# A change to a kernel

A Trainium2 kernel in raw Bass for eight cores. Each change is traced through the code before it is run; then its result is given, and at the end why.

## The inputs

From the reference program:

~~~python
kernel_name = 'mk_recurrent_d1_jaxref_1024_73f9ab'
def setup_inputs(seed: int = 0):
    np.random.seed(seed)
    _w = jnp.asarray
    def _L0_attn_setup():
        import jax, jax.numpy as jnp
        import numpy as np
        BS, L, D, N = (4, 2048, 1024, 16)
        key = jax.random.key(seed)
        ks = jax.random.split(key, 8)
        s = 1.0 / np.sqrt(D)
        x = jax.random.normal(ks[0], (BS, L, D), dtype=jnp.float32)
        W1 = jax.random.uniform(ks[1], (D, D), jnp.float32, -s, s)
        b1 = jax.random.uniform(ks[2], (D,), jnp.float32, -s, s)
        W2 = jax.random.uniform(ks[3], (D, N), jnp.float32, -s, s)
        b2 = jax.random.uniform(ks[4], (N,), jnp.float32, -s, s)
        W3 = jax.random.uniform(ks[5], (D, N), jnp.float32, -s, s)
        b3 = jax.random.uniform(ks[6], (N,), jnp.float32, -s, s)
        A = jax.random.normal(ks[7], (D, N), jnp.float32) * np.sqrt(2.0 / (D + N))
        return {'x': x, 'W1': W1, 'b1': b1, 'W2': W2, 'b2': b2, 'W3': W3, 'b3': b3, 'A': A}
    _L0_attn_in = _L0_attn_setup()
    def _L0_ffn_setup():
        import jax, jax.numpy as jnp
        import numpy as np
        IN_FEATURES = 1024
        ACT_BITS = 4
        def _hadamard(size: int) -> np.ndarray:
            h = np.array([[1.0]], dtype=np.float64)
            while h.shape[0] < size:
                h = np.block([[h, h], [h, -h]])
            return (h / np.sqrt(size)).astype(np.float32)
        def _quantize_activations(x, bits=ACT_BITS):
            pos = 2 ** (bits - 1) - 1
            neg = 2 ** (bits - 1)
            scale = jnp.clip(jnp.max(jnp.abs(jax.lax.stop_gradient(x)), axis=-1, keepdims=True), 1e-05) / pos
            q = jnp.clip(jnp.round(x / scale), -neg, pos) * scale
            return x + jax.lax.stop_gradient(q - x)
        def _ternary_quantize_ste(w):
            scale = jnp.clip(jnp.mean(jnp.abs(jax.lax.stop_gradient(w)), axis=1, keepdims=True), 1e-05)
            n = w / scale
            tern = jnp.where(n > 0.5, 1.0, jnp.where(n < -0.5, -1.0, 0.0))
            q = tern * scale
            return w + jax.lax.stop_gradient(q - w)
        key = jax.random.key(seed)
        k1, k2 = jax.random.split(key)
        x = jax.random.normal(k1, (8, 8192, IN_FEATURES), dtype=jnp.float32)
        bound = 1.0 / np.sqrt(IN_FEATURES)
        weight = jax.random.uniform(k2, (1024, IN_FEATURES), dtype=jnp.float32, minval=-bound, maxval=bound)
        return {'x': x, 'weight': weight}
    _L0_ffn_in = _L0_ffn_setup()
    _d = {
        "L0_attn_x": _L0_attn_in["x"],
        "L0_attn_W1": _L0_attn_in["W1"],
        "L0_attn_b1": _L0_attn_in["b1"],
        "L0_attn_W2": _L0_attn_in["W2"],
        "L0_attn_b2": _L0_attn_in["b2"],
        "L0_attn_W3": _L0_attn_in["W3"],
        "L0_attn_b3": _L0_attn_in["b3"],
        "L0_attn_A": _L0_attn_in["A"],
        "L0_ffn_weight": _L0_ffn_in["weight"],
    }
    _x0 = _d["L0_attn_x"]
    _d["L0_attn_x"] = jax.random.normal(jax.random.fold_in(jax.random.key(seed), 1), (2, 16384, 1024), dtype=_x0.dtype)
    del _x0
    return _d
~~~

## The kernel

This version passes the check below.

~~~python
import numpy as np
import ml_dtypes
from contextlib import ExitStack
import concourse.bass as bass
import concourse.mybir as mybir
from concourse.bass_utils import run_bass_kernel_spmd
F32 = mybir.dt.float32
BF16 = mybir.dt.bfloat16
F16 = mybir.dt.float16
AF = mybir.ActivationFunctionType
ALU = mybir.AluOpType
AX = mybir.AxisListType
NCORES = 8
DM = 1024
TPC = 32768 // NCORES
NT = TPC // 128
KC = 8
F = 4
LAG = 3
NX = 14
NXN = F + 3
NXT = F + 2
NQT = F + LAG + 1
NQD = 5
NP = 4
NS = 8
D_TAIL = NT - 2
T0 = 4
GROUPS = ((0, 1, 2), (3, 4, 5), (6, 7))
def _hadamard256_packed():
    h = np.array([[1.0]], dtype=np.float64)
    while h.shape[0] < 256:
        h = np.block([[h, h], [h, -h]])
    h = (h / 32.0).astype(np.float32)
    packed = h.reshape(2, 128, 256).transpose(1, 0, 2).reshape(128, 512)
    return np.ascontiguousarray(np.concatenate([packed, np.eye(128)], axis=1)).astype(np.float16)
def build_nc(nt=NT):
    nc = bass.Bass("TRN2", target_bir_lowering=False)
    x_hbm = nc.dram_tensor("x", [nt * 128, DM], F32, kind="ExternalInput").ap()
    w1_hbm = nc.dram_tensor("w1", [DM, DM], F32, kind="ExternalInput").ap()
    w23_hbm = nc.dram_tensor("w23", [DM, 32], F32, kind="ExternalInput").ap()
    b1_hbm = nc.dram_tensor("b1r", [1, DM], F32, kind="ExternalInput").ap()
    b23_hbm = nc.dram_tensor("b23r", [1, 32], F32, kind="ExternalInput").ap()
    wf_hbm = nc.dram_tensor("wf", [DM, DM], F32, kind="ExternalInput").ap()
    h_hbm = nc.dram_tensor("hpk", [128, 640], F16, kind="ExternalInput").ap()
    out_hbm = nc.dram_tensor("out", [nt * 128, DM], F32, kind="ExternalOutput").ap()
    with ExitStack() as es:
        S = lambda n, sh, dt: es.enter_context(nc.sbuf_tensor(n, sh, dt))
        SEM = lambda n: es.enter_context(nc.semaphore(n))
        W1c = [S(f"W1c{i}", [128, DM], BF16) for i in range(KC)]
        ternT = S("ternT", [128, KC * DM], BF16)
        Hs = S("Hs", [128, 640], F16)
        W23s = S("W23s", [128, KC * 32], BF16)
        w1r = S("w1r", [128, DM], BF16)
        w23r = S("w23r", [128, 32], BF16)
        c160 = S("c160", [128, 1], F32)
        ceps = S("ceps", [128, 1], F32)
        tgt = [S(f"tgt{i}", [128, DM], BF16) for i in range(2)]
        tlt = [S(f"tlt{i}", [128, DM], BF16) for i in range(2)]
        absum = [S(f"absum{i}", [128, 1], F32) for i in range(KC)]
        sw = [S(f"sw{i}", [128, 1], F32) for i in range(KC)]
        nsw = [S(f"nsw{i}", [128, 1], F32) for i in range(KC)]
        swh = [S(f"swh{i}", [128, 1], F32) for i in range(KC)]
        nswh = [S(f"nswh{i}", [128, 1], F32) for i in range(KC)]
        xb = [S(f"xb{i}", [128, DM], F32) for i in range(NX)]
        st6 = [S(f"st6_{i}", [128, 12], F32) for i in range(2)]
        mv = [S(f"mv{i}", [128, 2], F32) for i in range(4)]
        lnv = [S(f"lnv{i}", [128, 1], F32) for i in range(2)]
        rs = [S(f"rs{i}", [128, 1], F32) for i in range(4)]
        nm = [S(f"nm{i}", [128, 1], F32) for i in range(4)]
        xn = [S(f"xn{i}", [128, DM], F16) for i in range(NXN)]
        xnT = [S(f"xnT{i}", [128, DM], F16) for i in range(NXT)]
        uv = S("uv", [128, DM], F16)
        wq = [S(f"wq{i}", [128, DM], F16) for i in range(2)]
        mx = S("mx", [128, 1], F32)
        nsa = [S(f"nsa{i}", [128, 1], F32) for i in range(NS)]
        ninv = [S(f"ninv{i}", [128, 1], F32) for i in range(2)]
        cw = S("cw", [128, 16], F32)
        bc = S("bc", [128, 16], F32)
        dot = [S(f"dot{i}", [128, 1], F32) for i in range(2)]
        ncc = [S(f"ncc{i}", [128, 1], F32) for i in range(NS)]
        xqm = [S(f"xqm{i}", [128, DM], BF16) for i in range(2)]
        xqb = [S(f"xqb{i}", [128, DM], BF16) for i in range(2)]
        xqT = [S(f"xqT{i}", [128, DM], BF16) for i in range(NQT)]
        ez = S("ez", [128, DM], F32)
        delta = [S(f"delta{i}", [128, DM], F16) for i in range(2)]
        qd = [S(f"qd{i}", [128, DM], F16) for i in range(NQD)]
        eo = S("eo", [128, DM], F32)
        lo = S("lo", [128, DM], F32)
        sg = [S(f"sg{i}", [128, DM], F16) for i in range(2)]
        p = [S(f"p{i}", [128, DM], F32) for i in range(NP)]
        wfst = [p[0], p[1], p[2], p[3], eo, lo, xb[NX - 2], xb[NX - 1]]
        psZ = es.enter_context(nc.psum_tensor("psZ", [128, DM], F32))
        psH = es.enter_context(nc.psum_tensor("psH", [128, DM], F32))
        psO = [es.enter_context(nc.psum_tensor(f"psO{i}", [128, DM], F32)) for i in range(2)]
        sHS = SEM("sHS"); sW23 = SEM("sW23"); sB1 = SEM("sB1"); sB23 = SEM("sB23"); sR1 = SEM("sR1"); sR23 = SEM("sR23")
        sW1 = [SEM(f"sW1_{i}") for i in range(KC)]
        sWF = [SEM(f"sWF_{i}") for i in range(KC)]
        sX = [SEM(f"sX_{i}") for i in range(NX)]
        sXNT = [SEM(f"sXNT_{i}") for i in range(NXT)]
        sXQT = [SEM(f"sXQT_{i}") for i in range(NQT)]
        sST = [SEM(f"sST_{i}") for i in range(NP)]
        sSE = [SEM(f"sSE_{i}") for i in range(nt - D_TAIL)]
        pZ = SEM("pZ"); pO = SEM("pO"); pB = SEM("pB"); pH = SEM("pH"); pT = SEM("pT"); pX = SEM("pX")
        aXN = SEM("aXN"); aLV = SEM("aLV"); aRS = SEM("aRS"); aEZ = SEM("aEZ"); aLZ = SEM("aLZ")
        aRD = SEM("aRD"); aEO = SEM("aEO"); aLO = SEM("aLO"); aSG = SEM("aSG"); aAB = SEM("aAB"); aTE = SEM("aTE"); aXT = SEM("aXT")
        vK = SEM("vK"); vSR1 = SEM("vSR1"); vSR23 = SEM("vSR23"); vON = SEM("vON"); vCW = SEM("vCW"); vDOT = SEM("vDOT"); vU = SEM("vU"); vW = SEM("vW"); vP = SEM("vP")
        vQ = SEM("vQ"); vQS = SEM("vQS"); vMX = SEM("vMX"); vNS = SEM("vNS"); vNI = SEM("vNI"); vNC = SEM("vNC")
        vST = SEM("vST"); vMV = SEM("vMV"); vNM = SEM("vNM"); vSH = SEM("vSH"); vD = SEM("vD")
        vSW = SEM("vSW"); vSWH = SEM("vSWH"); vTG = SEM("vTG")
        gD = SEM("gD")
        W23s3 = W23s[:].rearrange("p (c n) -> p c n", c=KC)
        ternT3 = ternT[:].rearrange("p (c n) -> p c n", c=KC)
        T3 = lambda b: b[:].rearrange("p (c n) -> p c n", c=KC)
        def wait_xnt(eng, t):
            if t < T0:
                eng.wait_ge(aXT, t + 1)
            else:
                eng.wait_ge(sXNT[t % NXT], 16 * len([u for u in range(T0, t + 1) if u % NXT == t % NXT]))
        block = es.enter_context(nc.Block())
        @block.sync
        def _(sp):
            for c in range(-F - 5, nt):
                t = c + F - 1
                if 0 <= t < nt:
                    sp.wait_ge(vSH, t + 1)
                    if t >= NQT:
                        sp.wait_ge(pO, t - NQT + 1)
                    sp.dma_start(out=T3(xqT[t % NQT]), in_=T3(xqb[t % 2]),
                                 transpose=True).then_inc(sXQT[t % NQT], 16)
                t = c + F + 1
                if T0 <= t < nt:
                    sp.wait_ge(aXN, t + 1)
                    if t >= NXT:
                        sp.wait_ge(pZ, t - NXT + 1)
                    sp.dma_start(out=T3(xnT[t % NXT]), in_=T3(xn[t % NXN]),
                                 transpose=True).then_inc(sXNT[t % NXT], 16)
                t = c + F + 5
                if 0 <= t < nt:
                    if t >= NX:
                        sp.wait_ge(gD, t - NX + 1)
                    elif t >= NX - 2:
                        sp.wait_ge(vTG, 2 * KC)
                    sp.dma_start(out=xb[t % NX][:], in_=x_hbm[t * 128:(t + 1) * 128, :]).then_inc(sX[t % NX], 16)
                    if t == 0:
                        sp.dma_start(out=Hs[:], in_=h_hbm[:]).then_inc(sHS, 16)
            for t in range(D_TAIL, nt):
                sp.wait_ge(vD, t - D_TAIL + 1)
                sp.dma_start(out=out_hbm[t * 128:(t + 1) * 128, :],
                             in_=p[t % NP][:]).then_inc(sSE[t - D_TAIL], 16)
            for s in sSE:
                sp.wait_ge(s, 16)
        @block.tensor
        def _(pe):
            def z1(t):
                xT = xnT[t % NXT]
                wait_xnt(pe, t)
                if t == 0:
                    pe.wait_ge(vDOT, 1)
                    for ic in range(KC):
                        if ic == 0:
                            pe.wait_ge(sB1, 16)
                        else:
                            pe.wait_ge(vSR1, ic + 1)
                        for h in range(2):
                            last = pe.matmul(psZ[:, h * 512:(h + 1) * 512], xT[:, ic * 128:(ic + 1) * 128],
                                             W1c[ic][:, h * 512:(h + 1) * 512], start=(ic == 0), stop=(ic == KC - 1))
                    last.then_inc(pZ, 1)
                    return
                for h in range(2):
                    if h == 1:
                        pe.wait_ge(vDOT, t + 1)
                    for ic in range(KC):
                        last = pe.matmul(psZ[:, h * 512:(h + 1) * 512], xT[:, ic * 128:(ic + 1) * 128],
                                         W1c[ic][:, h * 512:(h + 1) * 512], start=(ic == 0), stop=(ic == KC - 1))
                last.then_inc(pZ, 1)
            def o3(t, h):
                o = psO[t % 2]
                if h == 0:
                    if t == 0:
                        pe.wait_ge(aTE, KC)
                    pe.wait_ge(sXQT[t % NQT], 16 * (t // NQT + 1))
                    if t >= 2:
                        pe.wait_ge(vP, t - 1)
                for ic in range(KC):
                    last = pe.matmul(o[:, h * 512:(h + 1) * 512], xqT[t % NQT][:, ic * 128:(ic + 1) * 128],
                                     ternT[:, ic * DM + h * 512:ic * DM + (h + 1) * 512],
                                     start=(ic == 0), stop=(ic == KC - 1))
                if h == 1:
                    last.then_inc(pO, 1)
            def bcm(t):
                wait_xnt(pe, t)
                pe.wait_ge(vON, t + 1)
                if t == 0:
                    pe.wait_ge(sB23, 16)
                else:
                    pe.wait_ge(aEZ, t)
                for ic in range(KC):
                    last = pe.matmul(psZ[:, 512:544], xnT[t % NXT][:, ic * 128:(ic + 1) * 128],
                                     W23s[:, ic * 32:(ic + 1) * 32], start=(ic == 0), stop=(ic == KC - 1))
                last.then_inc(pB, 1)
            def xh(t):
                pe.wait_ge(vW, t + 1)
                if t >= 1:
                    pe.wait_ge(aRD, t)
                for a in range(4):
                    for k in range(2):
                        last = pe.matmul(psH[:, a * 256:(a + 1) * 256],
                                         wq[t % 2][:, (2 * a + k) * 128:(2 * a + k + 1) * 128],
                                         Hs[:, k * 256:(k + 1) * 256], start=(k == 0), stop=(k == 1))
                last.then_inc(pH, 1)
            def turn(oc):
                pe.wait_ge(vTG, 2 * oc + 2)
                if oc >= 2:
                    pe.wait_ge(aTE, oc - 1)
                elif oc == 0:
                    pe.wait_ge(aXT, T0)
                for ic in range(KC):
                    sl = slice(ic * 128, (ic + 1) * 128)
                    pe.matmul(psO[oc % 2][:, sl], tgt[oc % 2][:, sl], Hs[:, 512:640], start=True, stop=False)
                    last = pe.matmul(psO[oc % 2][:, sl], tlt[oc % 2][:, sl], Hs[:, 512:640], start=False, stop=True)
                last.then_inc(pT, 1)
            def turn_x(t):
                pe.wait_ge(aXN, t + 1)
                if t == 0:
                    pe.wait_ge(sHS, 16)
                if t >= 2:
                    pe.wait_ge(aXT, t - 1)
                for ic in range(KC):
                    sl = slice(ic * 128, (ic + 1) * 128)
                    last = pe.matmul(psO[t % 2][:, sl], xn[t % NXN][:, sl], Hs[:, 512:640], start=True, stop=True)
                last.then_inc(pX, 1)
            for c in range(-F - 1, nt + LAG):
                if 0 <= c + F + 1 < T0:
                    turn_x(c + F + 1)
                if 0 <= c < nt:
                    z1(c)
                if 0 <= c - LAG < nt:
                    o3(c - LAG, 0)
                if 0 <= c + 1 < nt:
                    bcm(c + 1)
                if 0 <= c - LAG < nt:
                    o3(c - LAG, 1)
                if 0 <= c + F < nt:
                    xh(c + F)
                if 0 <= c < len(GROUPS):
                    for oc in GROUPS[c]:
                        turn(oc)
        @block.scalar
        def _(ac):
            ac.preload_act_table_set("natural_log_exp_and_others")
            for c in range(-F - 2, nt + LAG):
                t = c + F - 1
                if 0 <= t < nt:
                    ac.wait_ge(vNI, t + 1)
                    if t >= 2:
                        ac.wait_ge(vSH, t - 1)
                    ac.activation(xqm[t % 2][:], psH[:], AF.Identity, scale=ninv[t % 2][:],
                                  bias=c160[:]).then_inc(aRD, 1)
                t = c
                if 0 <= t < nt:
                    ac.wait_ge(pZ, t + 1)
                    ac.activation(ez[:], psZ[:], AF.Exp).then_inc(aEZ, 1)
                    ac.wait_ge(aEZ, t + 1)
                    if t >= 2:
                        ac.wait_ge(vQ, t - 1)
                    ac.activation(delta[t % 2][:], ez[:], AF.Ln, bias=1.0).then_inc(aLZ, 1)
                t = c + F + 1
                if 0 <= t < nt:
                    ac.wait_ge(vNM, t + 1)
                    if t >= NXN:
                        ac.wait_ge(vQ, t - NXN + 1)
                    ac.activation(xn[t % NXN][:], xb[t % NX][:], AF.Identity,
                                  bias=nm[t % 4][:], scale=rs[t % 4][:]).then_inc(aXN, 1)
                if 0 <= t < T0:
                    ac.wait_ge(pX, t + 1)
                    ac.activation(xnT[t % NXT][:], psO[t % 2][:], AF.Copy).then_inc(aXT, 1)
                t = c + F + 2
                if 0 <= t < nt:
                    if t == 0:
                        ac.wait_ge(vK, 2)
                    ac.wait_ge(vMV, t + 1)
                    ac.activation(lnv[t % 2][:], mv[t % 4][:, 1:2], AF.Ln, bias=ceps[:]).then_inc(aLV, 1)
                    ac.wait_ge(aLV, t + 1)
                    ac.activation(rs[t % 4][:], lnv[t % 2][:], AF.Exp, scale=-0.5).then_inc(aRS, 1)
                t = c - LAG
                if 0 <= t < nt:
                    ac.wait_ge(pO, t + 1)
                    ac.activation(eo[:], psO[t % 2][:], AF.Exp, scale=nsa[t % NS][:]).then_inc(aEO, 1)
                    ac.wait_ge(aEO, t + 1)
                    ac.activation(lo[:], eo[:], AF.Ln, bias=1.0).then_inc(aLO, 1)
                    ac.wait_ge(aLO, t + 1)
                    if t >= 2:
                        ac.wait_ge(vQS, t - 1)
                    ac.activation(sg[t % 2][:], lo[:], AF.Exp, scale=-1.0).then_inc(aSG, 1)
                if 0 <= c < len(GROUPS):
                    for oc in GROUPS[c]:
                        ac.wait_ge(sWF[oc], 16)
                        if oc >= 2:
                            ac.wait_ge(aAB, oc - 1)
                        ac.activation(sg[oc % 2][:], wfst[oc][:], AF.Abs, accum_out=absum[oc][:]).then_inc(aAB, 1)
                    for oc in GROUPS[c]:
                        ac.wait_ge(pT, oc + 1)
                        ac.activation(ternT3[:, :, oc * 128:(oc + 1) * 128], T3(psO[oc % 2]),
                                      AF.Copy).then_inc(aTE, 1)
        @block.vector
        def _(dv):
            dv.memset(c160[:], 160.0).then_inc(vK, 1)
            dv.memset(ceps[:], 1e-5).then_inc(vK, 1)
            def stats(t, half):
                if half == 0:
                    dv.wait_ge(sX[t % NX], 16 * (t // NX + 1))
                dv.bn_stats(st6[t % 2][:, 6 * half:6 * half + 6],
                            xb[t % NX][:, 512 * half:512 * half + 512]).then_inc(vST, 1)
            def aggr(t):
                dv.wait_ge(vST, 2 * t + 2)
                dv.bn_aggr(mv[t % 4][:], st6[t % 2][:]).then_inc(vMV, 1)
            def negmean(t):
                dv.wait_ge(aRS, t + 1)
                dv.tensor_scalar(nm[t % 4][:], mv[t % 4][:, 0:1], rs[t % 4][:], -1.0,
                                 ALU.mult, ALU.mult).then_inc(vNM, 1)
            def stage1(t):
                xT = xnT[t % NXT]
                wait_xnt(dv, t)
                dv.tensor_tensor(uv[:, 0:512], xT[:, 0:512], xT[:, 512:DM], ALU.add).then_inc(vU, 1)
                dv.tensor_tensor(uv[:, 512:DM], xT[:, 0:512], xT[:, 512:DM], ALU.subtract).then_inc(vU, 1)
            def stage2(t):
                u3 = uv[:].rearrange("p (a b n) -> p a b n", a=2, b=2)
                w3 = wq[t % 2][:].rearrange("p (a b n) -> p a b n", a=2, b=2)
                dv.wait_ge(vU, 2 * t + 2)
                if t >= 2:
                    dv.wait_ge(pH, t - 1)
                dv.tensor_tensor(w3[:, :, 0, :], u3[:, :, 0, :], u3[:, :, 1, :], ALU.add)
                dv.tensor_tensor(w3[:, :, 1, :], u3[:, :, 0, :], u3[:, :, 1, :], ALU.subtract).then_inc(vW, 1)
                dv.memset(xnT[t % NXT][0:1, 0:128], 1.0).then_inc(vON, 1)
            def less_row0(ic):
                if ic == 0:
                    dv.wait_ge(sR1, 16)
                dv.wait_ge(sW1[ic], 16)
                dv.tensor_tensor(W1c[ic][:], W1c[ic][:], w1r[:], ALU.subtract).then_inc(vSR1, 1)
            def prep(oc):
                w = wfst[oc]
                dv.wait_ge(aAB, oc + 1)
                dv.tensor_scalar(sw[oc][:], absum[oc][:], 1.0 / DM, 1e-5, ALU.mult, ALU.max).then_inc(vSW, 1)
                dv.wait_ge(vSW, oc + 1)
                dv.tensor_single_scalar(swh[oc][:], sw[oc][:], 0.5, ALU.mult).then_inc(vSWH, 1)
                dv.tensor_single_scalar(nswh[oc][:], sw[oc][:], -0.5, ALU.mult).then_inc(vSWH, 1)
                dv.tensor_single_scalar(nsw[oc][:], sw[oc][:], -1.0, ALU.mult).then_inc(vSWH, 1)
                dv.wait_ge(vSWH, 3 * oc + 3)
                if oc >= 2:
                    dv.wait_ge(pT, oc - 1)
                dv.tensor_scalar(tgt[oc % 2][:], w[:], swh[oc][:], sw[oc][:], ALU.is_gt, ALU.mult).then_inc(vTG, 1)
                dv.tensor_scalar(tlt[oc % 2][:], w[:], nswh[oc][:], nsw[oc][:], ALU.is_lt, ALU.mult).then_inc(vTG, 1)
            for c in range(-F - 3, nt + LAG + 1):
                t = c
                if 0 <= t < nt:
                    dv.wait_ge(pB, t + 1)
                    dv.tensor_copy(cw[:], psZ[:, 528:544]).then_inc(vCW, 1)
                    dv.wait_ge(vCW, t + 1)
                    dv.scalar_tensor_tensor(bc[:], psZ[:, 512:528], 1.0, cw[:], ALU.mult, ALU.mult,
                                            accum_out=dot[t % 2][:]).then_inc(vDOT, 1)
                t = c + F - 1
                if 0 <= t < nt:
                    dv.wait_ge(pH, t + 1)
                    dv.tensor_reduce(mx[:], psH[:], AX.X, ALU.max, apply_absolute_value=True).then_inc(vMX, 1)
                    dv.wait_ge(vMX, t + 1)
                    dv.tensor_scalar(nsa[t % NS][:], mx[:], 1e-5, -1.0 / 7.0, ALU.max, ALU.mult).then_inc(vNS, 1)
                    dv.wait_ge(vNS, t + 1)
                    dv.reciprocal(ninv[t % 2][:], nsa[t % NS][:]).then_inc(vNI, 1)
                t = c + F
                if 0 <= t < nt:
                    stage1(t)
                    stage2(t)
                t = c - 1
                if 0 <= t < nt:
                    dv.wait_ge(aLZ, t + 1)
                    dv.tensor_tensor(qd[t % NQD][:], xn[t % NXN][:], delta[t % 2][:], ALU.mult).then_inc(vQ, 1)
                t = c - 1 - LAG
                if 0 <= t < nt:
                    dv.wait_ge(aSG, t + 1)
                    dv.wait_ge(vQ, t + 1)
                    dv.tensor_tensor(qd[t % NQD][:], qd[t % NQD][:], sg[t % 2][:], ALU.mult).then_inc(vQS, 1)
                t = c + F - 1
                if 0 <= t < nt:
                    dv.wait_ge(aRD, t + 1)
                    if t >= 2:
                        dv.wait_ge(sXQT[(t - 2) % NQT], 16 * ((t - 2) // NQT + 1))
                    dv.tensor_scalar(xqb[t % 2][:], xqm[t % 2][:], -160.0, -1.0, ALU.add, ALU.mult).then_inc(vSH, 1)
                t = c - 1 - LAG
                if 0 <= t < nt:
                    dv.wait_ge(vQS, t + 1)
                    dv.wait_ge(vNC, t + 1)
                    if t >= NP:
                        dv.wait_ge(sST[t % NP], 16 * (t // NP))
                    dv.scalar_tensor_tensor(p[t % NP][:], psO[t % 2][:], ncc[t % NS][:], qd[t % NQD][:],
                                            ALU.mult, ALU.mult).then_inc(vP, 1)
                    if t >= D_TAIL:
                        dv.wait_ge(vP, t + 1)
                        dv.tensor_tensor(p[t % NP][:], xb[t % NX][:], p[t % NP][:], ALU.subtract).then_inc(vD, 1)
                t = c + F + 3
                if 0 <= t < nt:
                    stats(t, 0)
                    stats(t, 1)
                t = c
                if 0 <= t < nt:
                    dv.wait_ge(vDOT, t + 1)
                    dv.tensor_scalar(ncc[t % NS][:], dot[t % 2][:], nsa[t % NS][:], None,
                                     ALU.mult).then_inc(vNC, 1)
                if 0 <= c + F + 3 < nt:
                    aggr(c + F + 3)
                if 0 <= c + F + 2 < nt:
                    negmean(c + F + 2)
                if c == -3:
                    dv.wait_ge(sW23, 16)
                    dv.wait_ge(sR23, 16)
                    dv.tensor_tensor(W23s3, W23s3, w23r[:].unsqueeze(1).broadcast_to([128, KC, 32]),
                                     ALU.subtract).then_inc(vSR23, 1)
                    less_row0(0)
                if c == -2:
                    for ic in range(1, 4):
                        less_row0(ic)
                if c == -1:
                    for ic in range(4, KC):
                        less_row0(ic)
                if 0 <= c < len(GROUPS):
                    for oc in GROUPS[c]:
                        prep(oc)
        @block.gpsimd
        def _(g):
            g.dma_start(out=W23s3, in_=w23_hbm.rearrange("(c p) n -> p c n", p=128)).then_inc(sW23, 16)
            g.dma_start(out=w23r[:], in_=w23_hbm[0:1, :].broadcast_to([128, 32])).then_inc(sR23, 16)
            g.dma_start(out=w1r[:], in_=w1_hbm[0:1, :].broadcast_to([128, DM])).then_inc(sR1, 16)
            g.wait_ge(sX[1], 16)
            for ic in range(KC):
                g.dma_start(out=W1c[ic][:], in_=w1_hbm[ic * 128:(ic + 1) * 128, :]).then_inc(sW1[ic], 16)
            g.wait_ge(vSR23, 1)
            g.dma_start(out=W23s[0:1, 0:32], in_=b23_hbm[:]).then_inc(sB23, 16)
            g.wait_ge(vSR1, 1)
            g.dma_start(out=W1c[0][0:1, :], in_=b1_hbm[:]).then_inc(sB1, 16)
            for oc in range(KC):
                if oc >= 2:
                    g.wait_ge(pH, oc // 2 + 2)
                g.dma_start(out=wfst[oc][:], in_=wf_hbm[oc * 128:(oc + 1) * 128, :]).then_inc(sWF[oc], 16)
            for t in range(D_TAIL):
                g.wait_ge(vP, t + 1)
                g.tensor_tensor(p[t % NP][:], xb[t % NX][:], p[t % NP][:], ALU.subtract).then_inc(gD, 1)
                g.wait_ge(gD, t + 1)
                g.dma_start(out=out_hbm[t * 128:(t + 1) * 128, :], in_=p[t % NP][:]).then_inc(sST[t % NP], 16)
            for s in range(NP):
                g.wait_ge(sST[s], 16 * len(range(s, D_TAIL, NP)))
    return nc
_CACHE = {}
def kernel(L0_attn_x, L0_attn_W1, L0_attn_b1, L0_attn_W2, L0_attn_b2,
           L0_attn_W3, L0_attn_b3, L0_attn_A, L0_ffn_weight):
    del L0_attn_A
    x = np.ascontiguousarray(np.asarray(L0_attn_x, dtype=np.float32).reshape(32768, DM))
    W1 = np.ascontiguousarray(np.asarray(L0_attn_W1, dtype=np.float32))
    W23 = np.ascontiguousarray(np.concatenate(
        [np.asarray(L0_attn_W2, dtype=np.float32), np.asarray(L0_attn_W3, dtype=np.float32)], axis=1))
    b1r = np.ascontiguousarray(np.asarray(L0_attn_b1, dtype=np.float32).reshape(1, DM))
    b23r = np.ascontiguousarray(np.concatenate(
        [np.asarray(L0_attn_b2, dtype=np.float32), np.asarray(L0_attn_b3, dtype=np.float32)]).reshape(1, 32))
    wf = np.ascontiguousarray(np.asarray(L0_ffn_weight, dtype=np.float32))
    if "nc" not in _CACHE:
        _CACHE["nc"] = build_nc()
        _CACHE["hpk"] = _hadamard256_packed()
    nc = _CACHE["nc"]
    common = dict(w1=W1, w23=W23, b1r=b1r, b23r=b23r, wf=wf, hpk=_CACHE["hpk"])
    in_maps = [dict(common, x=np.ascontiguousarray(x[i * TPC:(i + 1) * TPC])) for i in range(NCORES)]
    res = run_bass_kernel_spmd(nc, in_maps, core_ids=list(range(NCORES)))
    out = np.concatenate([np.asarray(r["out"]) for r in res.results], axis=0)
    return out.reshape(2, 16384, DM)
~~~

## The check

Each version is built for the chip and then run in the instruction-level simulator with its race detector on. The run must end, and the outputs must be finite and agree with the reference within bounds. A version can fail by a data race, a semaphore race, a deadlock, NaN or inf, wrong values, a read of memory that it has not written, or a refusal by the build. The simulator fills memory that was never written with NaN and refuses most reads of bytes that still belong to an earlier tile. The race detector takes semaphore waits and drains, with what follows from them, as order. Queue order serves between TensorE's matmuls and transposes, except in the row-tile case below; on another engine it does not order a compute instruction's write after an earlier compute instruction's read, whatever the distance. It also counts as data races, when nothing orders them, two engines on one PSUM bank and 32-partition quadrant, reads included; two matmuls from different row tiles of one tiling mode into one bank and quadrant; and two Pool instructions in which different Q7 cores both read or both write the same 16 partitions, the cores being counted from each operand's start partition. A wait on an engine's compute instruction covers its earlier compute instructions. Most reads of SBUF or PSUM bytes last written under another tensor's name are refused, padding included.

## Change 1, to the kernel above

~~~diff
--- before.py
+++ after.py
@@ -15,18 +15,19 @@
 TPC = 32768 // NCORES
 NT = TPC // 128
 KC = 8
-F = 4
-LAG = 3
-NX = 14
+F = 3
+LAG = 2
+NX = 12
 NXN = F + 3
 NXT = F + 2
 NQT = F + LAG + 1
-NQD = 5
+NQD = 4
 NP = 4
 NS = 8
 D_TAIL = NT - 2
-T0 = 4
-GROUPS = ((0, 1, 2), (3, 4, 5), (6, 7))
+TX = 5
+TQ = 3
+GROUPS = ((0, 1, 2, 3), (4, 5, 6, 7))
 def _hadamard256_packed():
     h = np.array([[1.0]], dtype=np.float64)
     while h.shape[0] < 256:
@@ -57,11 +58,12 @@
         ceps = S("ceps", [128, 1], F32)
         tgt = [S(f"tgt{i}", [128, DM], BF16) for i in range(2)]
         tlt = [S(f"tlt{i}", [128, DM], BF16) for i in range(2)]
-        absum = [S(f"absum{i}", [128, 1], F32) for i in range(KC)]
-        sw = [S(f"sw{i}", [128, 1], F32) for i in range(KC)]
-        nsw = [S(f"nsw{i}", [128, 1], F32) for i in range(KC)]
-        swh = [S(f"swh{i}", [128, 1], F32) for i in range(KC)]
-        nswh = [S(f"nswh{i}", [128, 1], F32) for i in range(KC)]
+        absum = S("absum", [128, KC], F32)
+        sw = S("sw", [128, KC], F32)
+        nsw = S("nsw", [128, KC], F32)
+        swh = S("swh", [128, KC], F32)
+        nswh = S("nswh", [128, KC], F32)
+        wfx = [S(f"wfx{i}", [128, DM], F32) for i in range(2)]
         xb = [S(f"xb{i}", [128, DM], F32) for i in range(NX)]
         st6 = [S(f"st6_{i}", [128, 12], F32) for i in range(2)]
         mv = [S(f"mv{i}", [128, 2], F32) for i in range(4)]
@@ -89,7 +91,7 @@
         lo = S("lo", [128, DM], F32)
         sg = [S(f"sg{i}", [128, DM], F16) for i in range(2)]
         p = [S(f"p{i}", [128, DM], F32) for i in range(NP)]
-        wfst = [p[0], p[1], p[2], p[3], eo, lo, xb[NX - 2], xb[NX - 1]]
+        wfst = [p[0], p[1], p[2], p[3], eo, lo, wfx[0], wfx[1]]
         psZ = es.enter_context(nc.psum_tensor("psZ", [128, DM], F32))
         psH = es.enter_context(nc.psum_tensor("psH", [128, DM], F32))
         psO = [es.enter_context(nc.psum_tensor(f"psO{i}", [128, DM], F32)) for i in range(2)]
@@ -101,9 +103,9 @@
         sXQT = [SEM(f"sXQT_{i}") for i in range(NQT)]
         sST = [SEM(f"sST_{i}") for i in range(NP)]
         sSE = [SEM(f"sSE_{i}") for i in range(nt - D_TAIL)]
-        pZ = SEM("pZ"); pO = SEM("pO"); pB = SEM("pB"); pH = SEM("pH"); pT = SEM("pT"); pX = SEM("pX")
+        pZ = SEM("pZ"); pO = SEM("pO"); pB = SEM("pB"); pH = SEM("pH"); pT = SEM("pT"); pX = SEM("pX"); pQ = SEM("pQ")
         aXN = SEM("aXN"); aLV = SEM("aLV"); aRS = SEM("aRS"); aEZ = SEM("aEZ"); aLZ = SEM("aLZ")
-        aRD = SEM("aRD"); aEO = SEM("aEO"); aLO = SEM("aLO"); aSG = SEM("aSG"); aAB = SEM("aAB"); aTE = SEM("aTE"); aXT = SEM("aXT")
+        aRD = SEM("aRD"); aEO = SEM("aEO"); aLO = SEM("aLO"); aSG = SEM("aSG"); aAB = SEM("aAB"); aTE = SEM("aTE"); aXT = SEM("aXT"); aQT = SEM("aQT")
         vK = SEM("vK"); vSR1 = SEM("vSR1"); vSR23 = SEM("vSR23"); vON = SEM("vON"); vCW = SEM("vCW"); vDOT = SEM("vDOT"); vU = SEM("vU"); vW = SEM("vW"); vP = SEM("vP")
         vQ = SEM("vQ"); vQS = SEM("vQS"); vMX = SEM("vMX"); vNS = SEM("vNS"); vNI = SEM("vNI"); vNC = SEM("vNC")
         vST = SEM("vST"); vMV = SEM("vMV"); vNM = SEM("vNM"); vSH = SEM("vSH"); vD = SEM("vD")
@@ -113,34 +115,39 @@
         ternT3 = ternT[:].rearrange("p (c n) -> p c n", c=KC)
         T3 = lambda b: b[:].rearrange("p (c n) -> p c n", c=KC)
         def wait_xnt(eng, t):
-            if t < T0:
+            if t < TX:
                 eng.wait_ge(aXT, t + 1)
             else:
-                eng.wait_ge(sXNT[t % NXT], 16 * len([u for u in range(T0, t + 1) if u % NXT == t % NXT]))
+                eng.wait_ge(sXNT[t % NXT], 16 * len([u for u in range(TX, t + 1) if u % NXT == t % NXT]))
+        def wait_xqt(eng, t):
+            if t < TQ:
+                eng.wait_ge(aQT, t + 1)
+            else:
+                eng.wait_ge(sXQT[t % NQT], 16 * len([u for u in range(TQ, t + 1) if u % NQT == t % NQT]))
         block = es.enter_context(nc.Block())
         @block.sync
         def _(sp):
             for c in range(-F - 5, nt):
+                t = c + F + 1
+                if TX <= t < nt:
+                    sp.wait_ge(aXN, t + 1)
+                    if t >= NXT:
+                        sp.wait_ge(pZ, t - NXT + 1)
+                    sp.dma_start(out=T3(xnT[t % NXT]), in_=T3(xn[t % NXN]),
+                                 transpose=True).then_inc(sXNT[t % NXT], 16)
                 t = c + F - 1
-                if 0 <= t < nt:
+                if TQ <= t < nt:
                     sp.wait_ge(vSH, t + 1)
                     if t >= NQT:
                         sp.wait_ge(pO, t - NQT + 1)
                     sp.dma_start(out=T3(xqT[t % NQT]), in_=T3(xqb[t % 2]),
                                  transpose=True).then_inc(sXQT[t % NQT], 16)
-                t = c + F + 1
-                if T0 <= t < nt:
-                    sp.wait_ge(aXN, t + 1)
-                    if t >= NXT:
-                        sp.wait_ge(pZ, t - NXT + 1)
-                    sp.dma_start(out=T3(xnT[t % NXT]), in_=T3(xn[t % NXN]),
-                                 transpose=True).then_inc(sXNT[t % NXT], 16)
                 t = c + F + 5
                 if 0 <= t < nt:
                     if t >= NX:
                         sp.wait_ge(gD, t - NX + 1)
-                    elif t >= NX - 2:
-                        sp.wait_ge(vTG, 2 * KC)
+                    elif 2 <= t < 8:
+                        sp.wait_ge(sX[t - 2], 16)
                     sp.dma_start(out=xb[t % NX][:], in_=x_hbm[t * 128:(t + 1) * 128, :]).then_inc(sX[t % NX], 16)
                     if t == 0:
                         sp.dma_start(out=Hs[:], in_=h_hbm[:]).then_inc(sHS, 16)
@@ -179,7 +186,7 @@
                 if h == 0:
                     if t == 0:
                         pe.wait_ge(aTE, KC)
-                    pe.wait_ge(sXQT[t % NQT], 16 * (t // NQT + 1))
+                    wait_xqt(pe, t)
                     if t >= 2:
                         pe.wait_ge(vP, t - 1)
                 for ic in range(KC):
@@ -214,7 +221,9 @@
                 if oc >= 2:
                     pe.wait_ge(aTE, oc - 1)
                 elif oc == 0:
-                    pe.wait_ge(aXT, T0)
+                    pe.wait_ge(aXT, TX)
+                else:
+                    pe.wait_ge(aQT, TQ)
                 for ic in range(KC):
                     sl = slice(ic * 128, (ic + 1) * 128)
                     pe.matmul(psO[oc % 2][:, sl], tgt[oc % 2][:, sl], Hs[:, 512:640], start=True, stop=False)
@@ -224,14 +233,22 @@
                 pe.wait_ge(aXN, t + 1)
                 if t == 0:
                     pe.wait_ge(sHS, 16)
-                if t >= 2:
-                    pe.wait_ge(aXT, t - 1)
+                else:
+                    pe.wait_ge(aXT, t)
                 for ic in range(KC):
                     sl = slice(ic * 128, (ic + 1) * 128)
-                    last = pe.matmul(psO[t % 2][:, sl], xn[t % NXN][:, sl], Hs[:, 512:640], start=True, stop=True)
+                    last = pe.matmul(psO[0][:, sl], xn[t % NXN][:, sl], Hs[:, 512:640], start=True, stop=True)
                 last.then_inc(pX, 1)
+            def turn_q(t):
+                pe.wait_ge(vSH, t + 1)
+                if t >= 1:
+                    pe.wait_ge(aQT, t)
+                for ic in range(KC):
+                    sl = slice(ic * 128, (ic + 1) * 128)
+                    last = pe.matmul(psO[1][:, sl], xqb[t % 2][:, sl], Hs[:, 512:640], start=True, stop=True)
+                last.then_inc(pQ, 1)
             for c in range(-F - 1, nt + LAG):
-                if 0 <= c + F + 1 < T0:
+                if 0 <= c + F + 1 < TX:
                     turn_x(c + F + 1)
                 if 0 <= c < nt:
                     z1(c)
@@ -243,13 +260,26 @@
                     o3(c - LAG, 1)
                 if 0 <= c + F < nt:
                     xh(c + F)
+                if 0 <= c + F - 1 < TQ:
+                    turn_q(c + F - 1)
                 if 0 <= c < len(GROUPS):
                     for oc in GROUPS[c]:
                         turn(oc)
         @block.scalar
         def _(ac):
             ac.preload_act_table_set("natural_log_exp_and_others")
+            def normal(t):
+                ac.wait_ge(vNM, t + 1)
+                if t >= NXN:
+                    ac.wait_ge(vQ, t - NXN + 1)
+                ac.activation(xn[t % NXN][:], xb[t % NX][:], AF.Identity,
+                              bias=nm[t % 4][:], scale=rs[t % 4][:]).then_inc(aXN, 1)
+                if t < TX:
+                    ac.wait_ge(pX, t + 1)
+                    ac.activation(xnT[t % NXT][:], psO[0][:], AF.Copy).then_inc(aXT, 1)
             for c in range(-F - 2, nt + LAG):
+                if 0 <= c + F + 1 < nt and c < 0:
+                    normal(c + F + 1)
                 t = c + F - 1
                 if 0 <= t < nt:
                     ac.wait_ge(vNI, t + 1)
@@ -261,20 +291,14 @@
                 if 0 <= t < nt:
                     ac.wait_ge(pZ, t + 1)
                     ac.activation(ez[:], psZ[:], AF.Exp).then_inc(aEZ, 1)
+                if 0 <= c + F + 1 < nt and c >= 0:
+                    normal(c + F + 1)
+                t = c
+                if 0 <= t < nt:
                     ac.wait_ge(aEZ, t + 1)
                     if t >= 2:
                         ac.wait_ge(vQ, t - 1)
                     ac.activation(delta[t % 2][:], ez[:], AF.Ln, bias=1.0).then_inc(aLZ, 1)
-                t = c + F + 1
-                if 0 <= t < nt:
-                    ac.wait_ge(vNM, t + 1)
-                    if t >= NXN:
-                        ac.wait_ge(vQ, t - NXN + 1)
-                    ac.activation(xn[t % NXN][:], xb[t % NX][:], AF.Identity,
-                                  bias=nm[t % 4][:], scale=rs[t % 4][:]).then_inc(aXN, 1)
-                if 0 <= t < T0:
-                    ac.wait_ge(pX, t + 1)
-                    ac.activation(xnT[t % NXT][:], psO[t % 2][:], AF.Copy).then_inc(aXT, 1)
                 t = c + F + 2
                 if 0 <= t < nt:
                     if t == 0:
@@ -283,6 +307,10 @@
                     ac.activation(lnv[t % 2][:], mv[t % 4][:, 1:2], AF.Ln, bias=ceps[:]).then_inc(aLV, 1)
                     ac.wait_ge(aLV, t + 1)
                     ac.activation(rs[t % 4][:], lnv[t % 2][:], AF.Exp, scale=-0.5).then_inc(aRS, 1)
+                t = c + F - 1
+                if 0 <= t < TQ:
+                    ac.wait_ge(pQ, t + 1)
+                    ac.activation(xqT[t % NQT][:], psO[1][:], AF.Copy).then_inc(aQT, 1)
                 t = c - LAG
                 if 0 <= t < nt:
                     ac.wait_ge(pO, t + 1)
@@ -298,7 +326,7 @@
                         ac.wait_ge(sWF[oc], 16)
                         if oc >= 2:
                             ac.wait_ge(aAB, oc - 1)
-                        ac.activation(sg[oc % 2][:], wfst[oc][:], AF.Abs, accum_out=absum[oc][:]).then_inc(aAB, 1)
+                        ac.activation(sg[oc % 2][:], wfst[oc][:], AF.Abs, accum_out=absum[:, oc:oc + 1]).then_inc(aAB, 1)
                     for oc in GROUPS[c]:
                         ac.wait_ge(pT, oc + 1)
                         ac.activation(ternT3[:, :, oc * 128:(oc + 1) * 128], T3(psO[oc % 2]),
@@ -338,19 +366,22 @@
                     dv.wait_ge(sR1, 16)
                 dv.wait_ge(sW1[ic], 16)
                 dv.tensor_tensor(W1c[ic][:], W1c[ic][:], w1r[:], ALU.subtract).then_inc(vSR1, 1)
+            def scales(g, a, b):
+                dv.wait_ge(aAB, b)
+                dv.tensor_scalar(sw[:, a:b], absum[:, a:b], 1.0 / DM, 1e-5, ALU.mult, ALU.max).then_inc(vSW, 1)
+                dv.wait_ge(vSW, g + 1)
+                dv.tensor_single_scalar(swh[:, a:b], sw[:, a:b], 0.5, ALU.mult).then_inc(vSWH, 1)
+                dv.tensor_single_scalar(nswh[:, a:b], sw[:, a:b], -0.5, ALU.mult).then_inc(vSWH, 1)
+                dv.tensor_single_scalar(nsw[:, a:b], sw[:, a:b], -1.0, ALU.mult).then_inc(vSWH, 1)
+                dv.wait_ge(vSWH, 3 * g + 3)
             def prep(oc):
                 w = wfst[oc]
-                dv.wait_ge(aAB, oc + 1)
-                dv.tensor_scalar(sw[oc][:], absum[oc][:], 1.0 / DM, 1e-5, ALU.mult, ALU.max).then_inc(vSW, 1)
-                dv.wait_ge(vSW, oc + 1)
-                dv.tensor_single_scalar(swh[oc][:], sw[oc][:], 0.5, ALU.mult).then_inc(vSWH, 1)
-                dv.tensor_single_scalar(nswh[oc][:], sw[oc][:], -0.5, ALU.mult).then_inc(vSWH, 1)
-                dv.tensor_single_scalar(nsw[oc][:], sw[oc][:], -1.0, ALU.mult).then_inc(vSWH, 1)
-                dv.wait_ge(vSWH, 3 * oc + 3)
                 if oc >= 2:
                     dv.wait_ge(pT, oc - 1)
-                dv.tensor_scalar(tgt[oc % 2][:], w[:], swh[oc][:], sw[oc][:], ALU.is_gt, ALU.mult).then_inc(vTG, 1)
-                dv.tensor_scalar(tlt[oc % 2][:], w[:], nswh[oc][:], nsw[oc][:], ALU.is_lt, ALU.mult).then_inc(vTG, 1)
+                dv.tensor_scalar(tgt[oc % 2][:], w[:], swh[:, oc:oc + 1], sw[:, oc:oc + 1],
+                                 ALU.is_gt, ALU.mult).then_inc(vTG, 1)
+                dv.tensor_scalar(tlt[oc % 2][:], w[:], nswh[:, oc:oc + 1], nsw[:, oc:oc + 1],
+                                 ALU.is_lt, ALU.mult).then_inc(vTG, 1)
             for c in range(-F - 3, nt + LAG + 1):
                 t = c
                 if 0 <= t < nt:
@@ -383,8 +414,10 @@
                 t = c + F - 1
                 if 0 <= t < nt:
                     dv.wait_ge(aRD, t + 1)
-                    if t >= 2:
-                        dv.wait_ge(sXQT[(t - 2) % NQT], 16 * ((t - 2) // NQT + 1))
+                    if TQ <= t - 2:
+                        wait_xqt(dv, t - 2)
+                    elif t >= 2:
+                        dv.wait_ge(pQ, t - 1)
                     dv.tensor_scalar(xqb[t % 2][:], xqm[t % 2][:], -160.0, -1.0, ALU.add, ALU.mult).then_inc(vSH, 1)
                 t = c - 1 - LAG
                 if 0 <= t < nt:
@@ -410,19 +443,16 @@
                     aggr(c + F + 3)
                 if 0 <= c + F + 2 < nt:
                     negmean(c + F + 2)
-                if c == -3:
+                if c == -2:
                     dv.wait_ge(sW23, 16)
                     dv.wait_ge(sR23, 16)
                     dv.tensor_tensor(W23s3, W23s3, w23r[:].unsqueeze(1).broadcast_to([128, KC, 32]),
                                      ALU.subtract).then_inc(vSR23, 1)
-                    less_row0(0)
-                if c == -2:
-                    for ic in range(1, 4):
-                        less_row0(ic)
                 if c == -1:
-                    for ic in range(4, KC):
+                    for ic in range(KC):
                         less_row0(ic)
                 if 0 <= c < len(GROUPS):
+                    scales(c, GROUPS[c][0], GROUPS[c][-1] + 1)
                     for oc in GROUPS[c]:
                         prep(oc)
         @block.gpsimd
@@ -430,17 +460,14 @@
             g.dma_start(out=W23s3, in_=w23_hbm.rearrange("(c p) n -> p c n", p=128)).then_inc(sW23, 16)
             g.dma_start(out=w23r[:], in_=w23_hbm[0:1, :].broadcast_to([128, 32])).then_inc(sR23, 16)
             g.dma_start(out=w1r[:], in_=w1_hbm[0:1, :].broadcast_to([128, DM])).then_inc(sR1, 16)
-            g.wait_ge(sX[1], 16)
             for ic in range(KC):
                 g.dma_start(out=W1c[ic][:], in_=w1_hbm[ic * 128:(ic + 1) * 128, :]).then_inc(sW1[ic], 16)
+            for oc in range(KC):
+                g.dma_start(out=wfst[oc][:], in_=wf_hbm[oc * 128:(oc + 1) * 128, :]).then_inc(sWF[oc], 16)
             g.wait_ge(vSR23, 1)
             g.dma_start(out=W23s[0:1, 0:32], in_=b23_hbm[:]).then_inc(sB23, 16)
             g.wait_ge(vSR1, 1)
             g.dma_start(out=W1c[0][0:1, :], in_=b1_hbm[:]).then_inc(sB1, 16)
-            for oc in range(KC):
-                if oc >= 2:
-                    g.wait_ge(pH, oc // 2 + 2)
-                g.dma_start(out=wfst[oc][:], in_=wf_hbm[oc * 128:(oc + 1) * 128, :]).then_inc(sWF[oc], 16)
             for t in range(D_TAIL):
                 g.wait_ge(vP, t + 1)
                 g.tensor_tensor(p[t % NP][:], xb[t % NX][:], p[t % NP][:], ALU.subtract).then_inc(gD, 1)
~~~

### Trace

1. Hunks in order.
- Constants: F 4→3, LAG 3→2, NX 14→12, NQD 5→4; hence NXN=6, NXT=5, NQT=6. TX=5 and TQ=3 replace T0=4. GROUPS becomes two groups of four.
- `absum`, `sw`, `nsw`, `swh`, `nswh` become [128, 8] tensors; `wfx` adds two [128, 1024] F32 staging tensors, and `wfst` slots 6 and 7 use them.
- Semaphores `pQ` and `aQT` are new; `wait_xqt` is new.
- Sync: the xnT transpose goes before the xqT transpose, the xqT transposes start at t=3, the `vTG` wait goes, and loads 2..7 wait on `sX[t - 2]`.
- Tensor: `turn_x` uses psO[0] only, `turn_q` uses psO[1], `turn(1)` waits on `aQT`.
- Scalar: `normal(t)` is placed first for c < 0, and after the `ez` Exp for c >= 0; an xqT copy for t < 3 is added.
- Vector: `scales` per group, the xqb guard, and the row-0 subtractions at c=-2 and c=-1.
- Pool: the wf loads move ahead with no `pH` waits; the `sX[1]` wait goes.

2. Space. Added: `wfx`, 2 × 4096 = 8192 bytes per partition. Removed: two xb (8192), one xn (2048), one xnT (2048), two xqT (4096), one qd (2048). The total shrinks. PSUM is unchanged: four tensors of 4 KiB, 16 KiB in all.

3. Do the early wf loads overwrite anything live? Their targets are `p[0..3]`, `eo`, `lo`, `wfx[0..1]`. The first other write of `eo` is at scalar c=2 and needs `pO`, which follows `pe.wait_ge(aTE, KC)`; `p[0]` is first written after `aSG`. All `prep` reads precede `pT`, hence `aTE`. The removed `vTG` wait protected xb[12] and xb[13], which no longer stage weights. No conflict arises.

4. xqb guard. For t=2, 3, 4 the vector engine waits `pQ >= t-1`, so turn_q(0), (1), (2) have read the slot; from t=5, `wait_xqt(dv, t - 2)` covers the transposing DMA. Slot counts: t=3, 4, 5 expect 16 on slots 3, 4, 5; t=6 expects 16 on slot 0, whose tile 0 was written by the scalar engine; t=9 expects 32 on slot 3. The counts agree with the DMAs issued.

5. psO during the start. Bank pair psO[0]: turn_x(t) waits `aXT >= t`, so the preceding copy is over. psO[1]: turn_q(t) waits `aQT >= t`. turn(0) waits `aXT >= 5`, turn(1) `aQT >= 3`, later turns `aTE`, o3(0) `aTE >= 8`. PSUM readers and writers are ordered, which the Trainium skill's PSUM page asks for by bank and quadrant.

6. Now the order of the two streams around c=0. The tensor loop starts at c=-4: `if 0 <= c + F + 1 < TX: turn_x(c + F + 1)`. With F=3 this gives turn_x(0) at c=-4, turn_x(1) at -3, turn_x(2) at -2, turn_x(3) at -1, and, as TX=5, turn_x(4) at c=0. In c=0 it stands before `z1(c)`, that is z1(0). turn_x(4) begins with `pe.wait_ge(aXN, t + 1)`, that is aXN >= 5.

7. Who raises aXN to 5? Only `normal(t)` increments it. Scalar loop from c=-5: c=-4 runs normal(0), then -3, -2, -1 run normal(1), (2), (3), under the `c < 0` clause. aXN stands at 4 after c=-1. At c=0 that clause is false; normal(4) comes from `if 0 <= c + F + 1 < nt and c >= 0`, placed after
`ac.wait_ge(pZ, t + 1)` and the `ez` Exp with t=0, so pZ >= 1 must come first.

8. Who raises pZ to 1? Only z1, at `last.then_inc(pZ, 1)`. z1(0) is on the tensor queue behind turn_x(4). So turn_x(4) needs normal(4); normal(4) is behind the Exp of tile 0; the Exp needs z1(0); z1(0) is behind turn_x(4). Is there reordering that could break this? The Trainium skill's tensor engine page lets the queue pull weight loads ahead but keeps matmuls in program order, and the wait on aXN stands in the tensor program before every instruction of z1(0). The scalar queue is strict FIFO, so normal(4) cannot pass the Exp.

9. Does the earlier version have such a cycle? There, T0=4 and F=4 put the last turn_x, turn_x(3), at c=-2, before any z1, and its `normal` part at scalar c=-2, before any pZ wait. The new TX=5 together with F=3 carries one turn into c=0, while the new scalar order moves normal(4) past the pZ wait.

10. Is c=0 reached? bcm(0) at tensor c=-1 waits `vON >= 1`, from stage1(0) at vector c=-3, and `sB23`, from vSR23 at vector c=-2. xh(2) at c=-1 needs vW 3, from vector c=-1, which needs aXT 3 and pH 2, from earlier passes. turn_q(1) at c=-1 needs vSH 2, from vector c=-1, after aRD 2 at scalar c=-1. All can proceed. Scalar c=-2 and c=-1 wait on pQ 1 and 2, raised at tensor c=-2 and -1. So both engines arrive at c=0 and stop: aXN at 4, pZ at 0.

11. Remaining places. `normal(t)` waits `vQ >= t - 5` for t >= 6, met one iteration before. Load t=12 waits gD >= 1, reached at vector c=3, while it is issued at sync c=4, so no cycle. `scales` waits aAB 4 then 8, raised before the `pT` waits. The per-column accumulator outputs are written as [128, 1] slices, legal. No earlier race is found in the start.

12. Weighing: the cycle in steps 6 to 8 uses static waits only and closes on every schedule, before any output is written. The version is expected to hang at c=0, with the tensor engine in turn_x(4) and the scalar engine at pZ >= 1.

Verdict before the run: it deadlocks (chance of passing: 2 in 100).

### Result

The version deadlocked.

~~~text
DeadlockException: Deadlock detected!
simulate(): machine quiescent with 5 timeline(s) still parked — deadlock:
  Core 0: PE waits for ACT, ACT waits for PE.
  Core 0: PE is stuck at I-377 (EventSemaphore, just before kernel.py:240): aXN (Sem158) is 4 and must be >= 5. ACT I-2385 (Activation, kernel.py:275) would add 1, but comes 3 instructions after I-2382, where ACT is stuck; 27 more instructions would add to it.
  Core 0: ACT is stuck at I-2382 (EventSemaphore, just before kernel.py:293): pZ (Sem151) is 0 and must be >= 1. PE I-412 (Matmult, kernel.py:173) would add 1, but comes 35 instructions after I-377, where PE is stuck; 31 more instructions would add to it.
  Core 0: PL is stuck at I-4410 (EventSemaphore, just before kernel.py:473): vP (Sem179) is 0 and must be >= 1. DVE I-3341 (TensorScalarPtr, kernel.py:428) would add 1, but comes 130 instructions after I-3211, where DVE is stuck; 31 more instructions would add to it.
  Core 0: SP is stuck at I-62 (EventSemaphore, just before kernel.py:136): aXN (Sem158) is 4 and must be >= 6. ACT I-2385 (Activation, kernel.py:275) would add 1, but comes 3 instructions after I-2382, where ACT is stuck; 27 more instructions would add to it.
  Core 0: DVE is stuck at I-3211 (EventSemaphore, just before kernel.py:348): aRS (Sem160) is 5 and must be >= 6. ACT I-2393 (Activation, kernel.py:309) would add 1, but comes 11 instructions after I-2382, where ACT is stuck; 26 more instructions would add to it.
~~~

## Trying a fix

Steps 6 to 8 found this fault. The message's PE wait, aXN 4 of 5, is `turn_x(4)`, and its ACT wait, pZ 0 of 1, is the Exp of tile 0. A repair must put normal(4) ahead of that wait: splitting the two calls at `TX` instead of at c = 0 does so and keeps all five PE turns.

~~~diff
--- before.py
+++ after.py
@@ -279,5 +279,5 @@
                     ac.activation(xnT[t % NXT][:], psO[0][:], AF.Copy).then_inc(aXT, 1)
             for c in range(-F - 2, nt + LAG):
-                if 0 <= c + F + 1 < nt and c < 0:
+                if 0 <= c + F + 1 < TX:
                     normal(c + F + 1)
                 t = c + F - 1
@@ -292,5 +292,5 @@
                     ac.wait_ge(pZ, t + 1)
                     ac.activation(ez[:], psZ[:], AF.Exp).then_inc(aEZ, 1)
-                if 0 <= c + F + 1 < nt and c >= 0:
+                if TX <= c + F + 1 < nt:
                     normal(c + F + 1)
                 t = c
~~~

normal(4) needs vNM 5 from the vector pass c = -1, then pX 5 from `turn_x(4)`, which now needs nothing behind z1(0). Tiles 5 onward keep their place and have no turn on PE. Each tile is still normalised once, and space and counts stay. The remaining risk is a race or wait that the hang hid in the shorter rings; `NQD` of 4 looks covered, because DVE waits on its own `vCW` each pass. Chance of passing: 88 in 100.

The patched version passed the check.

The run confirms that splitting `normal` at `TX` removes the cycle; the patched version was not run on a chip. It cures the fault and gives up, for tile 4 alone, the place behind the `ez` Exp. The try's "must" is too strong: `TX = 4` would take the turn out of the pass c = 0 and might serve too, not run, at the cost of a PE turn. The forecast's "waits on its own `vCW` each pass" is false: that wait stands only in passes with `0 <= t < nt`.

## Why change 1 failed

The rule comes from the code: a wait holds everything behind it on its engine, so a turn must not stand ahead of the work that its own input needs through another engine. Before the change, `T0 = 4` with `F = 4` kept every `turn_x` out of the passes that run `z1`. The Trainium skill's tensor engine page lets only weight loads be pulled ahead and calls ScalarE's queue strict FIFO, so a chip would hang too (not run).

The trace in hindsight. The verdict was right, by the real cause: steps 6 to 8 decided it.
Step 9, "the new scalar order moves normal(4) past the pZ wait", is false: the earlier scalar code already placed the `aXN` activation after the pZ wait and both the `ez` and `delta` activations; for c >= 0 the change moves it earlier, before the `delta` Ln. The constants and the turn's place made the cycle.
Step 10, `vON` "from stage1(0)", is false: `stage2(0)` raises it, still at vector c=-3.
The result settles step 10's question: both engines do reach c=0. The patched version's pass bears out that no further fault was hidden behind the hang.

To carry over. When a change to prologue constants shifts start-up work into the first main iteration, list for that iteration each engine's waits in program order and check that none stands ahead of the instruction that feeds, through another engine, the count it needs.
